# A change to a kernel

A Trainium2 kernel in raw Bass. Each change is traced through the code before it is run; then its result is given, and at the end why.

## The inputs

From the reference program:

~~~python
kernel_name = 'mk_conv_attn_hybrid_d2_conv_nhwc512_r4_d98976'
~~~

The reference program's inputs, by name, type and shape:

~~~text
x: float32 [16, 32, 32, 128]
L0_conv_qkv_w: float32 [384, 128]
L0_conv_q_bias: float32 [128]
L0_conv_v_bias: float32 [128]
L0_conv_logit_scale: float32 [16, 1, 1]
L0_conv_cpb_w1: float32 [128, 2]
L0_conv_cpb_b1: float32 [128]
L0_conv_cpb_w2: float32 [16, 128]
L0_conv_proj_w: float32 [128, 128]
L0_conv_proj_b: float32 [128]
L0_conv_norm1_g: float32 [128]
L0_conv_norm1_b: float32 [128]
L0_conv_fc1_w: float32 [512, 128]
L0_conv_fc1_b: float32 [512]
L0_conv_fc2_w: float32 [128, 512]
L0_conv_fc2_b: float32 [128]
L0_conv_norm2_g: float32 [128]
L0_conv_norm2_b: float32 [128]
L1_attn_Wqkv: float32 [128, 384]
L1_attn_Wout: float32 [128, 128]
L1_attn_bout: float32 [128]
L1_attn_conv_w: float32 [33, 1, 2, 16]
L1_ffn_gate_w: float32 [8, 128]
L1_ffn_gate_b: float32 [8]
L1_ffn_sw1: float32 [2, 512, 128]
L1_ffn_sb1: float32 [2, 512]
L1_ffn_sw2: float32 [2, 128, 512]
L1_ffn_sb2: float32 [2, 128]
L1_ffn_rw1: float32 [8, 512, 128]
L1_ffn_rb1: float32 [8, 512]
L1_ffn_rw2: float32 [8, 128, 512]
L1_ffn_rb2: float32 [8, 128]
~~~

## The kernel

This version passes the check below. Parts that the changes do not touch are left out, as marked.

~~~python
from contextlib import ExitStack
import math
import numpy as np
import concourse.bass as bass
from concourse import mybir
F32 = mybir.dt.float32
F16 = mybir.dt.float16
ALU = mybir.AluOpType
ACT = mybir.ActivationFunctionType
X = mybir.AxisListType.X
C = 128
P = 128
HW = 32
WS, SS = 8, 4
N = WS * WS
T = HW * HW
NP = T // P
NH, HD = 16, 8
# ... lines 19 to 25 left out
WSCALE = 64.0
# ... lines 27 to 32 left out
    def __init__(self, sem, per, by=1):
        self.sem, self.per, self.by = sem, per, by
    def at(self, turn, n):
        return turn * (self.per * self.by) + n * self.by
def window_constants():
# ... lines 38 to 46 left out
    for hs in (slice(0, -WS), slice(-WS, -SS), slice(-SS, None)):
        for ws in (slice(0, -WS), slice(-WS, -SS), slice(-SS, None)):
# ... lines 49 to 51 left out
    keys = np.zeros((4, 32, 4, 4, N), np.float16)
    queries[:, :, :, 12] = 1.0
    for kind in range(4):
        wy, half = (3 if kind >= 2 else 0), kind % 2
        for i in range(4):
            keys[:, i, kind, i, :] = -1.0
        for w in range(2):
            m = img[8 * wy + y, 8 * (2 * half + w) + x]
# ... lines 60 to 65 left out
    return rel, queries.reshape(P, 4, P), keys.reshape(P, 4, 4, N), y, x
def build(nc, NB, A, out):
    _, _, _, KY, KX = window_constants()
    with ExitStack() as ctx:
        def sb(name, shape, dt=F32):
            return ctx.enter_context(nc.sbuf_tensor(name, shape, dt))
# ... lines 72 to 81 left out
        x1d = nc.dram_tensor("x1_dram", [NB, T, C], F32).ap()
        mid = nc.dram_tensor("mid_dram", [NB, T, C], F32).ap()
        res = nc.dram_tensor("res_dram", [NB, T, C], F32).ap()
        psum = ctx.enter_context(nc.psum_tensor("psum", [P, 8 * 512], F32))
        def apart(eng):
            eng.sem_inc(s_apart, 1)
        def banks(i, n):
            return psum[:, 512 * i:512 * (i + n)]
        def bank(i):
            return banks(i, 1)
        ident = sb("ident", [P, P])
        ident16 = sb("ident16", [P, P], F16)
        w1hi = sb("w1hi", [P, NX, F], F16)
        w1lo = sb("w1lo", [P, NX, F], F16)
        w2hi = sb("w2hi", [P, NX, FC, C], F16)
        w2lo = sb("w2lo", [P, NX, FC, C], F16)
# ... lines 98 to 106 left out
        tri16 = sb("tri16", [P, P], F16)
        ones16 = sb("ones16", [P, P], F16)
        run16 = sb("run16", [P, NE], F16)
        ebase = sb("ebase", [P, NE])
        rconst = sb("rconst", [P, 18 + NR + 32])
        rid16 = sb("rid16", [P, 4], F16)
        xs = nc.dram_tensor("xs_dram", [(NE * RJ + 1) * TG, 2 * C], F16).ap()
# ... lines 114 to 117 left out
        def phase_setup(c1, W):
            with ExitStack() as c2:
                def sb(name, shape, dt=F32):
                    return c2.enter_context(nc.sbuf_tensor(name, shape, dt))
                def keep(name, shape, dt=F32):
                    W[name] = c1.enter_context(nc.sbuf_tensor(name, shape, dt))
                    return W[name]
                wqkT = keep("wqkT", [P, 3 * C])
                projT = keep("projT", [P, C])
                g1, be1, g2, be2 = (keep(n, [P, C]) for n in ("g1", "be1", "g2", "be2"))
                f1hi = keep("f1hi", [P, F], F16)
                f1lo = keep("f1lo", [P, F], F16)
                f1b = keep("f1b", [P, FC])
                f2T = keep("f2T", [P, FC, C])
                qb2 = keep("qb2", [64, 2 * C], F16)
                pb2 = keep("pb2", [64, C], F16)
                fb2 = keep("fb2", [64, C], F16)
                msk = keep("msk", [P, 4])
                eps = keep("eps", [P, NP])
                mx2 = keep("mx2", [P, 4, P], F16)
# ... lines 138 to 143 stand in the diff
                f1T = sb("f1T", [P, F])
                b16 = sb("b16", [64, 4 * C], F16)
                ls = sb("ls", [P, 1])
                vbcol = sb("vbcol", [P, P])
                cpw1 = sb("cpw1", [2, P])
# ... lines 149 to 153 left out
                sig = sb("sig", [P, N, NH])
                cm = sb("cm", [P, 4, C])
                loads = [(ident, "ident"), (ident16, "ident16"), (wqkv2, "wqkv2"), (wout, "wout"), (ones16, "ones16"),
                         (gw, "gw"), (gb, "gb"), (headmask, "headmask"), (b1, "b1"),
                         (wqkT, "wqkT"), (qb, "qb"), (projT, "projT"), (projb, "projb"), (vbcol, "vbcol"),
                         (g1, "g1"), (be1, "be1"), (g2, "g2"), (be2, "be2"), (f1T, "f1T"), (f1b, "f1b"),
                         (f2T, "f2T"), (f2b, "f2b"), (ls, "ls"), (cpw1, "cpw1"), (cpb1, "cpb1"), (cpw2, "cpw2"),
                         (rel, "rel"), (msk, "headcol"), (mx2, "mx2"), (selk, "selk")]
# ... lines 162 to 167 left out
                s_ve = sem("s_ve")
                s_po = sem("s_po")
                s_rel = sem("s_rel")
                with nc.Block() as block:
# ... lines 172 to 177 left out
                        sp.dma_start(cm[:, 2, :], A["wvT"]).then_inc(s_load, 16)
                        sp.dma_start(stage[:], A["w1"]).then_inc(s_w, 16)
                        sp.wait_ge(s_wdone, 2)
                        sp.dma_start(stage[:], A["w2"]).then_inc(s_w, 16)
                    @block.gpsimd
# ... lines 183 to 189 stand in the diff
                            gp.wait_ge(s_po, n)
                            gp.memset(vd[64 * k:64 * k + 64, :, :, :, k, HD:HD + 1].rearrange("p u a h d -> p (u a h) d"), 1.0)\
                                .then_inc(s_po, 1)
                            n += 1
                        gp.wait_ge(s_po, n)
# ... lines 195 to 198 left out
                    def _(ac):
                        ac.wait_ge(s_ve, 1)
# ... lines 201 to 209 left out
                        ac.activation(wvc[:], bank(3)[:, 0:C], ACT.Copy).then_inc(s_ac, 1)
                        ac.wait_ge(s_ac, 4)
                        for k in range(2):
                            half = slice(64 * k, 64 * k + 64)
                            ac.activation(rpbx[half].rearrange("q h n -> q n h"),
                                          sig[half].rearrange("q n (h k) -> q n h k", k=2)[:, :, :, k], ACT.Exp, scale=16.0)\
                                .then_inc(s_ac, 1)
                    @block.vector
                    def _(ve):
                        ve.wait_ge(s_load, LOADED)
                        ve.tensor_scalar(ls[:], ls[:], math.log(100.0), None, ALU.min).then_inc(s_ve, 1)
                        ve.tensor_tensor(cm[:, 0, :], cm[:, 0, :], cm[:, 1, :], ALU.mult).then_inc(s_ve, 1)
                        ve.wait_ge(s_pe, 4)
                        ve.tensor_copy(cm[:, 3, :], bank(4)[:, 0:C]).then_inc(s_ve, 1)
                        ve.tensor_tensor(projb[:], projb[:], bank(5)[:, 0:C], ALU.add).then_inc(s_ve, 1)
                        n = 4
                        ve.wait_ge(s_ac, 1)
                        ve.tensor_scalar(msk[:], msk[:], ls[:, 0:1], None, ALU.mult).then_inc(s_ve, 1)
                        n += 1
                        ve.wait_ge(s_ve, 4)
                        ve.wait_ge(s_po, 7)
                        for dst, src, at, w in ((qb2, qb, 0, 2 * C), (pb2, projb, 2 * C, C), (fb2, f2b, 3 * C, C)):
                            ve.tensor_copy(b16[:, at:at + w], src[0:64, :]).then_inc(s_ve, 1)
                            ve.tensor_copy(dst[0:1, :], src[0:1, :]).then_inc(s_ve, 1)
                            n += 2
                            ve.wait_ge(s_ve, n)
                            ve.tensor_tensor(dst[32:33, :], src[32:33, :], b16[32:33, at:at + w], ALU.subtract).then_inc(s_ve, 1)
                            n += 1
                        ve.tensor_scalar(f1hi[:], f1T[:], WSCALE, None, ALU.mult).then_inc(s_ve, 1)
                        n += 1
# ... lines 240 to 245 stand in the diff
                            src = stage[:]
                            hi2 = hi[:].rearrange("p a b -> p (a b)") if not which else hi[:].rearrange("p a b c -> p (a b c)")
                            lo2 = lo[:].rearrange("p a b -> p (a b)") if not which else lo[:].rearrange("p a b c -> p (a b c)")
                            ve.tensor_scalar(hi2, src, WSCALE, None, ALU.mult).then_inc(s_wdone, 1)
                            wd += 1
                            ve.wait_ge(s_wdone, wd)
                            ve.scalar_tensor_tensor(out=lo2, in0=src, scalar=WSCALE, in1=hi2, op0=ALU.mult,
                                                    op1=ALU.subtract).then_inc(s_wdone, 1)
                            wd += 1
                    @block.tensor
                    def _(pe):
# ... lines 257 to 259 left out
                        for m in range(N):
                            ky, kx = int(KY[m]), int(KX[m])
                            for half in range(2):
                                for c in range(2):
                                    w = relx[:, 7 - kx + 4 * c, 7 - ky:15 - ky, :].rearrange("q a b -> q (a b)")
                                    i = pe.matmul(bank(1 + m // 32)[64 * half + 32 * c:64 * half + 32 * c + 32,
# ... lines 266 to 268 left out
                        pe.wait_ge(s_ve, 2)
                        pe.matmul(bank(4)[:, 0:C], cm[:, 0, :], wout[:], start=True, stop=True)
                        pe.matmul(bank(5)[:, 0:C], vbcol[:], projT[:], start=True, stop=True).then_inc(s_pe, 2)
                        pe.wait_ge(s_ve, 4)
                        pe.matmul(bank(3)[:, 0:C], cm[:, 2, :], cm[:, 3, :], start=True, stop=True).then_inc(s_pe, 1)
        def phase_attention(c1, W):
# ... lines 275 to 284 stand in the diff
            lg = sb("lg", [P, 4 * NH])
            rsq = sb("rsq", [P, 2, 4 * NH])
            kT = sb("kT", [P, 2, 2, P])
            qm = sb("qm", [P, 2, 2, 2, 2, 2, N])
            mT = sb("mT", [P, 2, P], F16)
            pT = sb("pT", [P, 2, 4, 2, 2 * N])
# ... lines 291 to 300 left out
            bias = rpbx[:].rearrange("p (j g) n -> p j (g n)", j=4)
            heads_out = bank(7)[:, 0:NH * (HD + 1)].rearrange("q (h d) -> q h d", d=HD + 1)
            psig = lambda name, per=1, by=1: signal("w_" + name, per, by)
            x_in = [psig(f"x_in{r}", 2, 16) for r in range(2)]
            stored = [psig(f"stored{p}", 1, 16) for p in range(2 * NP)]
            (s_ps, mx_ok, mT_ps, mT_ok, t_ps, pe_ok, o_ps, pd_ok, rs_ok, on_ok, onT_ps, onT_ok, v_ps, v_ok, pj_ps, st_ok, mv_ok, h_ok, ve_ok, rstd_ok,
# ... lines 307 to 314 stand in the diff
                def __init__(self, b, p):
                    if isinstance(b, int):
                        b, p = b + p // NP, p % NP
                    else:
                        b, p = (b + p // NP if p // NP else b), p % NP
                    self.b, self.p = b, p
                    self.u, self.odd, self.r = p // 2, p % 2, b % 2
                def real(self):
                    return not isinstance(self.b, int) or 0 <= self.b < NB
                def __add__(self, d):
                    return Pair(self.b, self.p + d)
                def __sub__(self, d):
                    return self + -d
                def kind(self):
                    return (2 if self.p >= 6 else 0) + self.odd
            def met(eng, s, q, n=1):
                if q.real():
                    eng.wait_ge(s.sem, (s.per * s.by) * NP * q.b + s.by * (s.per * q.p + n))
            def unit(eng, s, q, n=1):
                if q.real():
                    eng.wait_ge(s.sem, (s.per * s.by) * (NP // 2) * q.b + s.by * (s.per * q.u + n))
            PIECES = [4] * 6 + [8] * 2
            def landed(eng, q):
                if q.real():
                    eng.wait_ge(x_in[q.r].sem, x_in[q.r].at(q.b // 2 + 1, 0))
# ... lines 340 to 342 left out
            def pieces(q, dram):
                img = dram[q.b].rearrange("(y x) c -> y x c", y=HW)
                wy = q.p // 2
                for w in range(2):
                    for ch in range(2):
                        x0 = (WS * (2 * (q.p % 2) + w) + 4 * ch + SS) % HW
                        q0 = 64 * w + 32 * ch
                        if wy < 3:
                            yield q0, 32, img[8 * wy + SS:8 * wy + SS + 8, x0:x0 + 4, :]
                        else:
# ... lines 353 to 367 stand in the diff
                    load(0)
                    load(1)
                    def beat(s):
                        n = s + 12
                        if n.p == 0 and n.real() and n.b >= 2:
                            load(n.b)
                        q = s - 2
                        if q.real():
                            met(sp, x1_ok, q)
                            apart(sp)
# ... lines 378 to 380 left out
                    for p in range(2 * NP):
                        written(sp, Pair(NB - 2, p))
                @block.gpsimd
                def _(gp):
                    def beat(s):
                        q = s + 4
                        if q.real():
                            landed(gp, q)
                            written(gp, q - 16)
                            gp.tensor_tensor(x1[:, q.r, q.p, :], xw[:, q.r, q.p, :], be1[:], ALU.add).then_inc(xb_ok.sem, 1)
                        if s.real():
                            met(gp, pr_ok, s)
                            p = pT[:, s.odd, 0:2]
                            e = bias[:, 0:2].unsqueeze(2).to_broadcast([P, 2, 2, 2 * N])
                            gp.tensor_tensor(p, p, e, ALU.mult).then_inc(pe_ok.sem, 1)
                        q = s - 2
                        if q.real():
                            k = q.p % 4
                            met(gp, mv_ok, q)
                            apart(gp)
                            gp.tensor_tensor(rstd[:, k:k + 1], mv[:, k, 1:2], eps[:, 0:1], ALU.add).then_inc(ve_ok.sem, 1)
                            met(gp, ve_ok, q)
                            gp.tensor_tensor(rstd[:, k:k + 1], rstd[:, k:k + 1], nhalf[:, 0:1], ALU.pow)\
                                .then_inc(rstd_ok.sem, 1)
                            met(gp, rstd_ok, q)
                            met(gp, xb_ok, q)
                            met(gp, h_ok, q)
                            apart(gp)
# ... lines 409 to 414 stand in the diff
                    def masked(q, g):
                        if q.real():
                            ac.activation(qm[:, q.u % 2, :, g % 2, :, g // 2, :],
                                          bank(4)[:, 0:2 * P].rearrange("p (a w t) -> p a w t", a=2, w=2), ACT.Copy, scale=msk[:, g:g + 1]).then_inc(qm_ok.sem, 1)
                    def turned_out(q):
                        if q.real():
                            met(ac, onT_ps, q)
                            met(ac, pj_ps, q - 2)
                            ac.activation(onT[:, q.odd, :], bank(6)[:, 0:P], ACT.Copy).then_inc(onT_ok.sem, 1)
                    def turned_maxima(q):
                        if q.real():
                            met(ac, mT_ps, q)
                            met(ac, t_ps, q - 2)
                            ac.activation(mT[:, q.odd, :], bank(7)[:, 448:512].bitcast(F16), ACT.Copy).then_inc(mT_ok.sem, 1)
                    def exponential(q):
                        if q.real():
                            met(ac, t_ps, q)
                            met(ac, o_ps, q - 2)
                            for f in range(2):
                                ac.activation(pT[:, q.odd, 2 * f:2 * f + 2].rearrange("p j w n -> p j (w n)"), turned[:, 2 * f:2 * f + 2],
                                              ACT.Exp).then_inc(pr_ok.sem, 1)
                    def even(s):
                        q = s + 2
                        if q.real():
                            unit(ac, tr_ps, q)
                            met(ac, t_ps, q - 3)
                            ac.activation(kT[:, q.u % 2].rearrange("p a t -> p (a t)"), bank(4)[:, 2 * P:4 * P], ACT.Copy)\
                                .then_inc(kT_ok.sem, 1)
# ... lines 443 to 449 left out
                    def odd(s):
                        turned_out(s - 2)
                        q = s + 3
                        if q.real():
                            unit(ac, newton, q)
                            unit(ac, qn_ok, q - 2)
                            ac.activation(lg[:], nrm[:], ACT.Ln).then_inc(ln_ok.sem, 1)
                            unit(ac, ln_ok, q)
                            ac.activation(rsq[:, 0, :], lg[:], ACT.Exp, scale=-0.5).then_inc(seed_ok.sem, 1)
                        turned_maxima(s + 1)
                        q = s + 5
                        if q.real():
                            unit(ac, qk_ps, q)
                            unit(ac, tr_ps, q - 4)
                            ac.activation(qk[:, q.u % 2].rearrange("p a k c -> p (a k c)"), bank(4), ACT.Copy)\
                                .then_inc(qk_ok.sem, 1)
                        exponential(s)
                        if q.real():
                            unit(ac, qk_ok, q)
                            unit(ac, ss_ok, q - 2)
                            ac.activation(sq[:], qk[:, q.u % 2].rearrange("p a k c -> p (a k c)"), ACT.Square)\
                                .then_inc(sq_ok.sem, 1)
                        q = s + 3
                        if q.real():
                            unit(ac, v_ps, q)
                            met(ac, o_ps, q - 7)
# ... lines 476 to 483 stand in the diff
                def _(ve):
                    def beat(s):
                        q = s - 2
                        if q.real():
                            met(ve, o_ps, q)
                            ve.reciprocal(rs[:], heads_out[:, :, HD]).then_inc(rs_ok.sem, 1)
                            met(ve, rs_ok, q)
                            met(ve, onT_ps, q - 2)
                            ve.tensor_tensor(on[:, q.odd, :].rearrange("p (h d) -> p h d", d=HD), heads_out[:, :, 0:HD],
                                             rs[:].unsqueeze(2).to_broadcast([P, NH, HD]), ALU.mult).then_inc(on_ok.sem, 1)
                        q = s + 1
                        if q.real():
                            met(ve, s_ps, q)
                            met(ve, mT_ps, q - 2)
                            ve.tensor_reduce(mx2[:, q.kind(), :].rearrange("p (j r) -> p j r", j=4)[:, :, 0:4],
                                             heads.rearrange("q j (g m) -> q j g m", g=4), X, ALU.max).then_inc(mx_ok.sem, 1)
                        q = s - 1
                        if q.real():
                            met(ve, pr_ok, q, 2)
                            p = pT[:, q.odd, 2:4]
                            e = bias[:, 2:4].unsqueeze(2).to_broadcast([P, 2, 2, 2 * N])
                            ve.tensor_tensor(p, p, e, ALU.mult).then_inc(pd_ok.sem, 1)
                        def done(q, i, n):
                            i.then_inc(newton.sem, 1)
                            unit(ve, newton, q, n)
                        y0, t = rsq[:, 0, :], rsq[:, 1, :]
                        q = s + 4
                        if not s.odd and q.real():
                            unit(ve, sq_ok, q)
# ... lines 513 to 519 stand in the diff
                            done(q, ve.tensor_tensor(t, y0, y0, ALU.mult), 2)
                            done(q, ve.scalar_tensor_tensor(out=t, in0=t, scalar=-0.5, in1=nrm[:], op0=ALU.mult, op1=ALU.mult), 3)
                            done(q, ve.scalar_tensor_tensor(out=y0, in0=t, scalar=1.5, in1=y0, op0=ALU.add, op1=ALU.mult), 4)
                            q3 = qk[:, q.u % 2].rearrange("p a k (h d) -> p (a k h) d", d=HD)
                            ve.tensor_tensor(q3, q3, y0.unsqueeze(2).to_broadcast([P, 4 * NH, HD]), ALU.mult)\
                                .then_inc(qn_ok.sem, 1)
                        q = s - 2
                        if q.real():
# ... lines 528 to 532 left out
                            apart(ve)
# ... lines 534 to 536 left out
                            ve.scalar_tensor_tensor(out=h1[:, q.odd, :], in0=y, scalar=mv[:, k, 0:1], in1=g1[:],
                                                    op0=ALU.subtract, op1=ALU.mult).then_inc(h_ok.sem, 1)
                    beats(ve, beat)
                @block.tensor
                def _(pe):
                    high = lambda a: a.bitcast(BF16).rearrange("p (n two) -> p n two", two=2)[:, :, 1]
                    def rows(j):
                        return slice(32 * j, 32 * j + 32)
                    def half(w):
                        return slice(64 * w, 64 * w + 64)
                    def scores(q):
                        unit(pe, kT_ok, q)
                        unit(pe, qm_ok, q, 4)
                        met(pe, pr_ok, q - 2, 2)
                        met(pe, mx_ok, q - 1)
                        for w in range(2):
                            for k in range(2):
                                for j in range(4):
                                    i = pe.matmul(bank(j)[:, 64 * (2 * w + k):64 * (2 * w + k) + 64],
                                                  high(qm[rows(j), q.u % 2, q.odd, k, w].rearrange("p g t -> p (g t)")),
                                                  high(kT[rows(j), q.u % 2, q.odd, half(w)]), start=True, stop=True)
                        i.then_inc(s_ps.sem, 1)
                    def turned_scores(q):
                        met(pe, mx_ok, q + 1)
                        met(pe, mT_ok, q)
                        for w in range(2):
                            for k in range(2):
                                for j in range(4):
                                    pe.matmul(bank(j)[half(k), 256 + P * w:256 + P * w + P], selk[rows(j), q.kind(), 2 * w + k, :],
                                              mT[rows(j), q.odd, :], start=(w == 0), stop=False, skip_group_check=True)
                        for w in range(2):
                            for k in range(2):
                                for j in range(4):
                                    i = pe.matmul(bank(j)[half(k), 256 + P * w:256 + P * w + P],
                                                  kT[rows(j), q.u % 2, q.odd, half(w)],
# ... lines 572 to 574 left out
                    def sums(q):
                        met(pe, pe_ok, q)
                        met(pe, pd_ok, q)
                        unit(pe, v_ok, q)
                        met(pe, on_ok, q - 1)
                        met(pe, mT_ok, q + 2)
                        for j in range(4):
                            for g in range(2):
                                for w in range(2):
                                    h = 2 * j + g
                                    i = pe.matmul(bank(7)[half(w), 2 * (HD + 1) * h:2 * (HD + 1) * (h + 1)],
                                                  pT[:, q.odd, j, w, N * g:N * g + N],
                                                  vd[:, q.u, 2 * q.odd + w, h].rearrange("p k d -> p (k d)"), start=True, stop=True)
# ... lines 588 to 593 left out
                    def project(q):
                        if q.real():
                            met(pe, onT_ok, q)
                            pe.matmul(bank(6)[:, P:2 * P], onT[:, q.odd, :], projT[:], start=True, stop=False)
                            pe.matmul(bank(6)[:, P:2 * P], ones16[0:64, :], pb2[:], start=False, stop=True)\
                                .then_inc(pj_ps.sem, 1)
                    def even(s):
                        q = s + 2
                        if q.real():
                            unit(pe, qn_ok, q)
                            unit(pe, qk_ok, q + 2)
                            for k in range(2):
                                for a in range(2):
                                    i = pe.transpose(bank(4)[:, P * (2 * k + a):P * (2 * k + a) + P], qk[:, q.u % 2, a, k, :],
                                                     ident[:])
                            i.then_inc(tr_ps.sem, 1)
# ... lines 610 to 635 stand in the diff
                            scores(s + 1)
                        if s.odd:
# ... lines 638 to 644 stand in the diff
                            met(pe, mT_ok, q - 1)
                            met(pe, on_ok, q - 3)
# ... lines 647 to 652 stand in the diff
                    beats(pe, beat)
        def phase_mlp(W):
            TURNS = NB // 2
            assert NB % 2 == 0
            with ExitStack() as c1:
                def sb(name, shape, dt=F32):
                    return c1.enter_context(nc.sbuf_tensor(name, shape, dt))
                f1hi, f1lo, f1b, f2T, fb2, g2, be2, eps = (W[k] for k in "f1hi f1lo f1b f2T fb2 g2 be2 eps".split())
                xm = sb("f_xm", [P, 4, 4, C])
                xh = sb("f_xh", [P, 2, 4 * P], F16)
                xl = sb("f_xl", [P, 2, 4 * P], F16)
# ... lines 664 to 670 left out
                tr_ps, hi_ok, lo_ok, ve_ok, rstd_ok, xb_ok = (
                    signal("f_" + k, 1) for k in "tr_ps hi_ok lo_ok ve_ok rstd_ok xb_ok".split())
                h_ps, gl_ok, o_ps, st_ok, mv_ok, g_ok, x_ok = (
                    signal("f_" + k, 4) for k in "h_ps gl_ok o_ps st_ok mv_ok g_ok x_ok".split())
# ... lines 675 to 678 left out
                    def real(self):
                        return not isinstance(self.g, int) or 0 <= self.g < TURNS
# ... lines 681 to 687 left out
                def met(eng, s, q, n=1):
                    if q.real():
                        eng.wait_ge(s.sem, (s.per * s.by * 4) * q.g + s.by * (s.per * q.k + n))
                def chunk(eng, s, q, f):
                    met(eng, s, q + f // FC, f % FC + 1)
                def landed(eng, q):
                    if q.real():
                        eng.wait_ge(x_in[q.k].sem, 16 * (q.g + 1))
# ... lines 696 to 705 left out
                with nc.Block() as block:
                    @block.sync
                    def _(sp):
                        def load(q):
                            if q.real():
                                p = q - 4
                                if p.real():
                                    sp.wait_ge(stored[p.k].sem, 16 * (p.g + 1))
                                    apart(sp)
                                sp.dma_start(xm[:, q.k], q.rows(x1d)).then_inc(x_in[q.k].sem, 16)
                        load(Group(0, 0))
                        def group(s):
                            load(s + 2)
                            q = s - 1
                            if q.real():
                                met(sp, x_ok, q, 4)
                                apart(sp)
# ... lines 723 to 727 left out
                    def _(gp):
                        def group(s):
                            if s.real():
                                landed(gp, s)
                                met(gp, tr_ps, s)
                                apart(gp)
# ... lines 734 to 736 left out
                            if q.real():
                                met(gp, mv_ok, q, 4)
                                apart(gp)
                                gp.tensor_tensor(rstd[:], mv[:, :, 1], eps[:, 0:4], ALU.add).then_inc(ve_ok.sem, 1)
                                met(gp, ve_ok, q)
                                apart(gp)
# ... lines 743 to 745 left out
                    def _(ac):
                        def group(s):
                            for f in range(FC):
                                if s.real():
                                    met(ac, h_ps, s, f + 1)
                                    chunk(ac, o_ps, s - 1, f)
                                    ac.activation(gl[:, f, :], bank(2 + f % 2), ACT.Gelu, bias=f1b[:, f:f + 1],
                                                  scale=1.0 / WSCALE).then_inc(gl_ok.sem, 1)
                                q = s + 1
                                if f == 1 and q.real():
                                    met(ac, tr_ps, q)
                                    met(ac, h_ps, q - 2, 4)
                                    ac.activation(xh[:, q.r, :], bank(q.r), ACT.Copy).then_inc(hi_ok.sem, 1)
                        groups(ac, group)
                    @block.vector
                    def _(ve):
                        def group(s):
# ... lines 763 to 766 left out
                            def tile_spread(t):
                                met(ve, st_ok, q, t + 1)
                                apart(ve)
                                ve.bn_aggr(mv[:, t, :], st[:, t, :]).then_inc(mv_ok.sem, 1)
                            def tile_centre(t):
                                met(ve, mv_ok, q, t + 1)
                                ve.scalar_tensor_tensor(out=h2[:, t, :], in0=bank(4 + q.r)[:, C * t:C * t + C],
                                                        scalar=mv[:, t, 0:1], in1=g2[:], op0=ALU.subtract, op1=ALU.mult)\
# ... lines 775 to 784 left out
                            if x.real():
                                met(ve, hi_ok, x)
                                met(ve, h_ps, x - 2, 4)
                                ve.tensor_tensor(xl[:, x.r, :], bank(x.r), xh[:, x.r, :], ALU.subtract).then_inc(lo_ok.sem, 1)
# ... lines 789 to 798 left out
                    def _(pe):
                        def turn(q):
                            if q.real():
                                landed(pe, q)
# ... lines 803 to 805 left out
                                i.then_inc(tr_ps.sem, 1)
                        def hidden(q, f):
                            q, f = q + f // FC, f % FC
                            if q.real():
# ... lines 810 to 814 left out
                                w = slice(f * P, f * P + P)
                                pe.matmul(b, f1hi[:, w], xh[:, q.r, :], start=True, stop=False)
                                pe.matmul(b, f1hi[:, w], xl[:, q.r, :], start=False, stop=False)
                                pe.matmul(b, f1lo[:, w], xh[:, q.r, :], start=False, stop=True).then_inc(h_ps.sem, 1)
                        def output(q, f):
                            if q.real():
                                if f == 0:
                                    met(pe, g_ok, q - 2, 4)
                                    pe.matmul(bank(4 + q.r), ones16[0:64, :], fb2[:].unsqueeze(1).to_broadcast([64, 4, C]),
# ... lines 824 to 836 left out
        def phase_landmarks(lnT, klA, xA, xTA, yA, stR, stC):
            assert NB % 2 == 0
            TURNS = NB // 2
            with ExitStack() as c1:
                def sb(name, shape, dt=F32):
                    return c1.enter_context(nc.sbuf_tensor(name, shape, dt))
# ... lines 843 to 866 left out
                lt_ps, lt_ok, kT_ps, kT_ok, v_ps, v_ok, bar_ok, r2_ok = (
# ... lines 868 to 877 left out
                    def real(self):
                        return not isinstance(self.g, int) or 0 <= self.g < TURNS
# ... lines 880 to 885 left out
                def met(eng, s, q, n=1):
                    if q.real():
                        eng.wait_ge(s.sem, (s.per * s.by * 8) * q.g + s.by * (s.per * q.k + n))
# ... lines 889 to 903 left out
                with nc.Block() as block:
# ... lines 905 to 927 left out
                    def _(ac):
                        def step(j):
# ... lines 930 to 944 left out
                            if stage == 0 and x.real():
                                known(ac, lnT_ok, x - 4)
                                known(ac, v_ps, x - 4, 2)
                                for u in range(2):
                                    known(ac, lt_ps, x, u + 1)
                                    ac.activation(lt[:, 512 * u:512 * u + 512], bank(7), ACT.Copy).then_inc(lt_ok.sem, 1)
                            if stage in (1, 2) and x.real():
# ... lines 952 to 954 left out
                                ac.activation(kT[x.odd][:, 512 * u:512 * u + 512], bank(7), ACT.Copy).then_inc(kT_ok.sem, 1)
                            if stage == 1 and y.real():
                                known(ac, xT_ps, y)
                                ac.activation(xTA[:, y.image(), :], bank(7)[0:LM, :], ACT.Copy).then_inc(xT_ok.sem, 1)
                        steps(ac, step)
                    @block.vector
                    def _(ve):
                        def step(j):
# ... lines 963 to 995 left out
                            if stage == 3 and z.real():
                                known(ve, rstd_ok, z)
                                for t in range(NP):
                                    ve.tensor_scalar(t_in[:, t, :], t_in[:, t, :], mv[:, t, 0:1], rstd[:, t:t + 1],
                                                     ALU.subtract, ALU.mult).then_inc(xn_ok.sem, 1)
# ... lines 1001 to 1043 left out
                    def _(pe):
                        def step(j):
# ... lines 1046 to 1054 left out
                            def values(u):
# ... lines 1056 to 1058 left out
                                i.then_inc(v_ps.sem, 1)
# ... lines 1060 to 1127 left out
        def phase_pinv(xA, xTA, yA, zA, stR, stC):
            G = min(4, NB)
            with ExitStack() as c1:
                def sb(name, shape, dt=F32):
                    return c1.enter_context(nc.sbuf_tensor(name, shape, dt))
# ... lines 1133 to 1164 left out
                with nc.Block() as block:
# ... lines 1166 to 1179 left out
                    def _(ac):
                        def bring(g):
                            for i in range(G):
                                if not first(g):
                                    ac.wait_ge(prod.sem, prod.at(g - 1, i + 1))
                                ac.activation(xts[:, i, :], xTA[:, g * G + i, :], ACT.Copy).then_inc(xt_in.sem, 1)
# ... lines 1186 to 1191 left out
                    def _(ve):
# ... lines 1193 to 1210 left out
                        def group(g):
                            def ident_minus(i, k, n):
# ... lines 1213 to 1217 left out
                                else:
                                    ve.tensor_tensor(tm[:, i], eye, ps, ALU.subtract).then_inc(t_ok.sem, 1)
# ... lines 1220 to 1223 left out
                            for i in range(G):
                                ve.wait_ge(a_ok.sem, a_ok.at(g, i + 1))
                                ve.tensor_tensor(tm[:, i], i64[:, 0, :].unsqueeze(1).to_broadcast([P, 4, LM]),
                                                 ay[:, i, :, 0:LM], ALU.subtract).then_inc(t_ok.sem, 1)
# ... lines 1228 to 1246 left out
                    def _(pe):
# ... lines 1248 to 1253 left out
                        def group(g):
# ... lines 1255 to 1260 left out
                            half = lambda k: slice(64 * k, 64 * k + 64)
# ... lines 1262 to 1293 left out
        def phase_mix(lnT, klA, zA, posA, wts):
            assert NB % 2 == 0
            TURNS = NB // 2
            with ExitStack() as c1:
                def sb(name, shape, dt=F32):
                    return c1.enter_context(nc.sbuf_tensor(name, shape, dt))
# ... lines 1300 to 1319 left out
                xh = sb("m_xh", [P, T], F16)
# ... lines 1321 to 1368 left out
                    def real(self):
                        return not isinstance(self.g, int) or 0 <= self.g < TURNS
# ... lines 1371 to 1376 left out
                def met(eng, s, q):
                    if q.real():
                        eng.wait_ge(s.sem, (s.by * 16) * q.g + s.by * (q.k + 1))
# ... lines 1380 to 1395 left out
                with nc.Block() as block:
                    @block.sync
                    def _(sp):
# ... lines 1399 to 1415 left out
                        sp.wait_ge(stored.sem, stored.at(NB, 0))
                    @block.gpsimd
                    def _(gp):
# ... lines 1419 to 1422 left out
                        for k in range(2):
                            for half in range(2):
                                gp.wait_ge(zd_set, n)
                                gp.memset(zd[k][64 * half:64 * half + 64, :, half, AD:AD + 1], 1.0).then_inc(zd_set, 1)
# ... lines 1427 to 1430 left out
                        def step(j):
# ... lines 1432 to 1466 left out
                            if j.t == 5 and y.real():
                                known(gp, hi_ok, y, 2)
                                gp.tensor_copy(x16[:, y.image(), 0:T], xh[:]).then_inc(keep_ok.sem, 1)
# ... lines 1470 to 1484 left out
                    def _(ac):
                        def step(j):
# ... lines 1487 to 1493 left out
                            if q.real():
                                met(ac, onT_ps, q)
                                met(ac, w_ps, q - 2)
                                ac.activation(onT[:, q.r, :], bank(0)[:, 0:P], ACT.Copy).then_inc(onT_ok.sem, 1)
# ... lines 1498 to 1506 left out
                            if j.t == 1 and x.real():
                                met(ac, w_ps, j - 2)
                                ac.activation(lt[x.odd][:], lnT[:, x.image(), :], ACT.Copy).then_inc(lt_in.sem, 1)
# ... lines 1510 to 1514 left out
                            if j.t == 3 and y.real():
# ... lines 1516 to 1518 left out
                                for u in range(2):
                                    known(ac, xf_ps, y, u + 1)
                                    s = slice(512 * u, 512 * u + 512)
                                    ac.activation(xf[:, s], bank((1, 7)[u]), ACT.Copy).then_inc(xf_ok.sem, 1)
                                    ac.activation(xh[:, s], bank((1, 7)[u]), ACT.Copy).then_inc(hi_ok.sem, 1)
# ... lines 1524 to 1528 left out
                    def _(ve):
# ... lines 1530 to 1532 left out
                        def soft(q):
# ... lines 1534 to 1538 left out
                            ve.tensor_tensor(e1[:, q.r], s, m1[:, q.r, :].unsqueeze(2).to_broadcast([P, AH, LM]),
                                             ALU.subtract).then_inc(d_ok.sem, 1)
# ... lines 1541 to 1627 left out
                        def step(j):
# ... lines 1629 to 1655 left out
                            if j.t == 2 and y.real():
                                known(ve, rstd_ok, y)
                                known(ve, xtok_ok, y - NP)
                                for t in range(NP):
                                    ve.tensor_scalar(xn[:, t, :], t2[y.odd][:, t, :], mv[:, t, 0:1], rstd[:, t:t + 1],
                                                     ALU.subtract, ALU.mult).then_inc(xn_ok.sem, 1)
                            if j.t == 5 and y.real():
# ... lines 1663 to 1665 left out
                                ve.tensor_tensor(x16[:, y.image(), T:2 * T], xf[:], xh[:], ALU.subtract).then_inc(lo_ok.sem, 1)
# ... lines 1667 to 1766 left out
        def phase_experts(lnT, posA, wts):
# ... lines 1768 to 1770 left out
            with ExitStack() as c1:
                def sb(name, shape, dt=F32):
                    return c1.enter_context(nc.sbuf_tensor(name, shape, dt))
# ... lines 1774 to 1797 left out
                cnt_ps, slot_ps, tab_ps, zero_ok, pad_ok, tab_ok = (
                    sem("e_" + k) for k in "cnt_ps slot_ps tab_ps zero_ok pad_ok tab_ok".split())
# ... lines 1800 to 1804 left out
                h_ps, g_ok, hi_a, hi_v, lo_ok, y_ps = (sem("e_" + k) for k in "h_ps g_ok hi_a hi_v lo_ok y_ps".split())
# ... lines 1806 to 1825 left out
                with nc.Block() as block:
# ... lines 1827 to 1904 left out
                    def _(ve):
# ... lines 1906 to 1952 left out
                        def keep(s):
                            ve.wait_ge(y_ps, FC * (s + 1))
                            if s >= 2:
                                ve.wait_ge(y_out[s % 2], 16 * (s // 2))
                            ve.tensor_scalar(yo[:, s % 2].rearrange("p t c -> p (t c)"), bank(4 + s % 2), 1.0 / WSCALE, None,
                                             ALU.mult).then_inc(yo_ok, 1)
# ... lines 1959 to 2003 left out
                    def _(pe):
                        pe.matmul(bank(6)[:, 0:NE], ones16[:], run16[:], start=True, stop=True).then_inc(cnt_ps, 1)
# ... lines 2006 to 2065 left out
        with ExitStack() as first:
            W = {}
# ... lines 2068 to 2076 left out
        with ExitStack() as c2:
            def sb2(name, shape):
                return c2.enter_context(nc.sbuf_tensor(name, shape, F32))
# ... lines 2080 to 2096 left out
    I = {k: np.asarray(v) for k, v in inp.items()}
# ... lines 2098 to 2146 left out
def kernel(**inputs):
# ... lines 2148 to 2153 left out
    NB = arrays["in_x"].shape[0]
# ... lines 2155 to 2158 left out
~~~

## The check

Each version is built for the chip and then run in the instruction-level simulator with its race detector on. The run must end, and the outputs must be finite and agree with the reference within bounds. A version can fail by a data race, a semaphore race, a deadlock, NaN or inf, wrong values, a read of memory that it has not written, or a refusal by the build. The simulator fills memory that was never written with NaN and refuses most reads of bytes that still belong to an earlier tile. The race detector takes semaphore waits and drains, with what follows from them, as order. Queue order serves between TensorE's matmuls and transposes, except in the row-tile case below; on another engine it does not order a compute instruction's write after an earlier compute instruction's read, whatever the distance. It also counts as data races, when nothing orders them, two engines on one PSUM bank and 32-partition quadrant, reads included; two matmuls from different row tiles of one tiling mode into one bank and quadrant; and two Pool instructions in which different Q7 cores both read or both write the same 16 partitions, the cores being counted from each operand's start partition. A wait on an engine's compute instruction covers its earlier compute instructions. Most reads of SBUF or PSUM bytes last written under another tensor's name are refused, padding included.

## Change 1, to the kernel above

~~~diff
--- before.py
+++ after.py
@@ -138,6 +138,9 @@
                 selk = keep("selk", [P, 4, 4, N], F16)
                 rpbx = keep("rpbx", [P, NH // 2, N])
                 vd = keep("vd", [P, 4, 4, NH // 2, 2, HD + 1])
+                whi = keep("whi", [P, 3 * C], F16)
+                wlo = keep("wlo", [P, 3 * C], F16)
+                lift = keep("lift", [64, P], F16)
                 qb = sb("qb", [P, 2 * C])
                 projb = sb("projb", [P, C])
                 f2b = sb("f2b", [P, C])
@@ -183,7 +186,7 @@
                     def _(gp):
                         n = 0
                         for t, value in ((nhalf, -0.5), (ones1, 1.0), (eps, 1e-5), (vd, 0.0), (qb2, 0.0),
-                                         (pb2, 0.0), (fb2, 0.0)):
+                                         (pb2, 0.0), (fb2, 0.0), (lift, WSCALE)):
                             gp.memset(t[:], value).then_inc(s_po, 1)
                             n += 1
                         for k in range(2):
@@ -240,6 +243,11 @@
                         ve.wait_ge(s_ve, n)
                         ve.scalar_tensor_tensor(out=f1lo[:], in0=f1T[:], scalar=WSCALE, in1=f1hi[:], op0=ALU.mult,
                                                 op1=ALU.subtract).then_inc(s_ve, 1)
+                        ve.tensor_scalar(whi[:], wqkT[:], WSCALE, None, ALU.mult).then_inc(s_ve, 1)
+                        n += 2
+                        ve.wait_ge(s_ve, n)
+                        ve.scalar_tensor_tensor(out=wlo[:], in0=wqkT[:], scalar=WSCALE, in1=whi[:], op0=ALU.mult,
+                                                op1=ALU.subtract).then_inc(s_ve, 1)
                         wd = 0
                         for which, (hi, lo) in enumerate(((w1hi, w1lo), (w2hi, w2lo))):
                             ve.wait_ge(s_w, 16 * which + 16)
@@ -275,10 +283,12 @@
             BF16 = mybir.dt.bfloat16
             def sb(name, shape, dt=F32):
                 return c1.enter_context(nc.sbuf_tensor(name, shape, dt))
-            wqkT, projT, g1, be1, qb2, pb2, msk, eps, mx2, selk, rpbx, vd = (
-                W[k] for k in "wqkT projT g1 be1 qb2 pb2 msk eps mx2 selk rpbx vd".split())
+            projT, g1, be1, qb2, pb2, msk, eps, mx2, selk, rpbx, vd, whi, wlo, lift = (
+                W[k] for k in "projT g1 be1 qb2 pb2 msk eps mx2 selk rpbx vd whi wlo lift".split())
             xw = sb("xw", [P, 2, NP, C])
             xT = sb("xT", [P, 2, 2 * NP, N])
+            xh = sb("xh", [P, 2, 4, N], F16)
+            xl = sb("xl", [P, 2, 4, N], F16)
             qk = sb("qk", [P, 2, 2, 2, C])
             sq = sb("sq", [P, 4 * C])
             nrm = sb("nrm", [P, 4 * NH])
@@ -307,8 +317,8 @@
              xb_ok, x1_ok, hr_ok) = (psig(k) for k in (
                  "s_ps mx_ok mT_ps mT_ok t_ps pe_ok o_ps pd_ok rs_ok on_ok onT_ps onT_ok v_ps v_ok pj_ps st_ok mv_ok h_ok ve_ok rstd_ok "
                  "xb_ok x1_ok hr_ok").split())
-            qk_ps, qk_ok, sq_ok, ss_ok, ln_ok, seed_ok, qn_ok, tr_ps, kT_ok = (
-                psig(k) for k in "qk_ps qk_ok sq_ok ss_ok ln_ok seed_ok qn_ok tr_ps kT_ok".split())
+            xh_ok, xl_ok, qk_ps, qk_ok, sq_ok, ss_ok, ln_ok, seed_ok, qn_ok, tr_ps, kT_ok = (
+                psig(k) for k in "xh_ok xl_ok qk_ps qk_ok sq_ok ss_ok ln_ok seed_ok qn_ok tr_ps kT_ok".split())
             pr_ok = psig("pr_ok", 2)
             qm_ok, newton = psig("qm_ok", 4), psig("newton", 4)
             class Pair:
@@ -353,15 +363,15 @@
                             yield q0, 16, img[28:32, x0:x0 + 4, :]
                             yield q0 + 16, 16, img[0:4, x0:x0 + 4, :]
             def beats(eng, body):
-                for s in range(-5, NP * NB + 4):
+                for s in range(-7, NP * NB + 4):
                     body(Pair(0, s))
             with nc.Block() as block:
                 @block.sync
                 def _(sp):
                     def load(b):
                         met(sp, xb_ok, Pair(b - 2, 7))
-                        unit(sp, v_ps, Pair(b - 2, 6))
-                        unit(sp, qk_ps, Pair(b - 2, 6))
+                        unit(sp, xh_ok, Pair(b - 2, 6))
+                        unit(sp, xl_ok, Pair(b - 2, 6))
                         apart(sp)
                         sp.dma_start(xT[:, b % 2], A["xT"][b]).then_inc(x_in[b % 2].sem, 16)
                         sp.dma_start(xw[:, b % 2], A["x"][b]).then_inc(x_in[b % 2].sem, 16)
@@ -409,6 +419,14 @@
                             gp.tensor_tensor(h1[:, q.odd, :], h1[:, q.odd, :], rstd[:, k:k + 1].to_broadcast([P, C]), ALU.mult)                                .then_inc(hr_ok.sem, 1)
                             met(gp, hr_ok, q)
                             gp.tensor_tensor(x1[:, q.r, q.p, :], x1[:, q.r, q.p, :], h1[:, q.odd, :], ALU.add).then_inc(x1_ok.sem, 1)
+                        q = s + 6
+                        if not s.odd and q.real():
+                            unit(gp, xh_ok, q)
+                            unit(gp, qk_ps, q - 4)
+                            unit(gp, v_ps, q - 4)
+                            apart(gp)
+                            gp.tensor_tensor(xl[:, q.u % 2], xT[:, q.r, 2 * q.p:2 * q.p + 4], xh[:, q.u % 2], ALU.subtract)\
+                                .then_inc(xl_ok.sem, 1)
                     beats(gp, beat)
                 @block.scalar
                 def _(ac):
@@ -476,8 +494,15 @@
                             for k in range(2):
                                 half = slice(64 * k, 64 * k + 64)
                                 i = ac.activation(vd[half, q.u, :, :, k, 0:HD],
-                                                  bank(5)[half, 0:256].rearrange("p (w h d) -> p w h d", w=4, d=HD), ACT.Copy)
+                                                  bank(5)[half, 0:256].rearrange("p (w h d) -> p w h d", w=4, d=HD), ACT.Copy,
+                                                  scale=1.0 / WSCALE)
                             i.then_inc(v_ok.sem, 1)
+                        q = s + 7
+                        if q.real():
+                            landed(ac, q)
+                            unit(ac, qk_ps, q - 4)
+                            unit(ac, v_ps, q - 4)
+                            ac.activation(xh[:, q.u % 2], xT[:, q.r, 2 * q.p:2 * q.p + 4], ACT.Copy).then_inc(xh_ok.sem, 1)
                     ac.preload_act_table_set("natural_log_exp_and_others")
                     beats(ac, lambda s: odd(s) if s.odd else even(s))
                 @block.vector
@@ -513,7 +538,7 @@
                             ve.tensor_reduce(nrm[:], sq[:].rearrange("q (h d) -> q h d", d=HD), X, ALU.add)\
                                 .then_inc(ss_ok.sem, 1)
                             unit(ve, ss_ok, q)
-                            done(q, ve.tensor_scalar(nrm[:], nrm[:], 1e-24, None, ALU.max), 1)
+                            done(q, ve.tensor_scalar(nrm[:], nrm[:], 1e-24 * WSCALE ** 2, None, ALU.max), 1)
                         q = s + 3
                         if s.odd and q.real():
                             unit(ve, seed_ok, q)
@@ -610,26 +635,32 @@
                         out_first(s - 2)
                         q = s + 4
                         if q.real():
-                            landed(pe, q)
                             unit(pe, v_ok, q - 2)
                             for w in range(4):
                                 for k in range(2):
-                                    i = pe.matmul(bank(5)[half(k), N * w:N * w + N], xT[:, q.r, 2 * q.p + w, :],
-                                                  wqkT[:, 2 * C + 64 * k:2 * C + 64 * k + 64], start=True, stop=True)
+                                    o = bank(5)[half(k), N * w:N * w + N]
+                                    v = slice(2 * C + 64 * k, 2 * C + 64 * k + 64)
+                                    pe.matmul(o, xh[:, q.u % 2, w, :], whi[:, v], start=True, stop=False)
+                                    pe.matmul(o, xh[:, q.u % 2, w, :], wlo[:, v], start=False, stop=False)
+                                    i = pe.matmul(o, xl[:, q.u % 2, w, :], whi[:, v], start=False, stop=True)
                             i.then_inc(v_ps.sem, 1)
                     def odd(s):
                         out_first(s - 2)
                         q = s + 5
                         if q.real():
-                            landed(pe, q)
+                            unit(pe, xh_ok, q)
+                            unit(pe, xl_ok, q)
                             unit(pe, qk_ok, q - 2)
                             unit(pe, kT_ok, q - 4)
                             unit(pe, qm_ok, q - 4, 4)
                             for a in range(2):
                                 o = bank(4)[:, 2 * C * a:2 * C * a + 2 * C]
-                                x = xT[:, q.r, 2 * q.p + 2 * a:2 * q.p + 2 * a + 2].rearrange("p w t -> p (w t)")
-                                pe.matmul(o, x, wqkT[:, 0:2 * C], start=True, stop=False)
-                                i = pe.matmul(o, ones16[0:64, :], qb2[:], start=False, stop=True)
+                                h = xh[:, q.u % 2, 2 * a:2 * a + 2].rearrange("p w t -> p (w t)")
+                                l = xl[:, q.u % 2, 2 * a:2 * a + 2].rearrange("p w t -> p (w t)")
+                                pe.matmul(o, h, whi[:, 0:2 * C], start=True, stop=False)
+                                pe.matmul(o, h, wlo[:, 0:2 * C], start=False, stop=False)
+                                pe.matmul(o, l, whi[:, 0:2 * C], start=False, stop=False)
+                                i = pe.matmul(o, lift[:], qb2[:], start=False, stop=True)
                             i.then_inc(qk_ps.sem, 1)
                     def beat(s):
                         if (s + 1).real():
@@ -638,7 +669,6 @@
                             odd(s)
                         else:
                             even(s)
-                        project(s - 2)
                         q = s + 1
                         if q.real():
                             met(pe, mx_ok, q)
@@ -647,6 +677,7 @@
                             pe.transpose(bank(7)[:, 448:512].bitcast(F16), mx2[:, q.kind(), :], ident16[:]).then_inc(mT_ps.sem, 1)
                         if s.real():
                             turned_scores(s)
+                        project(s - 2)
                         q = s - 1
                         if q.real():
                             sums(q)
~~~

### Trace

1. Hunks in order.
- a) New SBUF tensors `whi`, `wlo` (F16 [P,384]) and `lift` (F16 [64,P]).
- b) The Pool memset list gains `lift`, so `s_po` gains one increment.
- c) Vector setup writes `whi`, `wlo`; `s_ve` count `n += 2`.
- d) New `xh`, `xl` (F16 [P,2,4,N]), semaphores `xh_ok`, `xl_ok`.
- e) `beats` starts at -7.
- f) `load` waits on `xh_ok`, `xl_ok` in place of `v_ps`, `qk_ps`.
- g) Pool writes `xl`; ScalarE writes `xh`; the `vd` copy and the `nrm` floor are rescaled.
- h) PE matmuls into banks 5 and 4 read `xh`, `xl`, `whi`, `wlo`, `lift`; `landed(pe, q)` is dropped twice.
- i) `project(s - 2)` (bank 6) moves after the bank 7 transpose and `turned_scores(s)`.

2. Setup, `s_po`. The memsets give counts 1 to 7 as before and `lift` gives 8. `ve.wait_ge(s_po, 7)` needs `qb2`, `pb2`, `fb2` (5, 6, 7) and still names the `fb2` memset. The Pool's own waits use `n`, which becomes 8, 9, 10. Lines 195 to 198 are left out. `lift` is first read in `phase_attention`, a later block.

3. Setup, `s_ve`. Four increments, then `msk` gives 5. Three loop trips of 3 give 14, `f1hi` gives 15, waited. `f1lo` is 16 and `whi` is 17; `n += 2` gives 17, so `wlo` reads `whi` only after it completes. `wqkT` was loaded before `ve.wait_ge(s_load, LOADED)`. The PE waits at 2 and 4 lie below the new increments.

4. Counts of `xh_ok`, `xl_ok`. `unit` waits for 4·b + u + 1, called unit number U+1 with U = 4b+u. ScalarE writes at odd s with q = s+7: s=-7 gives U=0, s=-5 gives U=1, s=1 gives `Pair(1,0)`, U=4. Pool writes at even s with q = s+6: s=-6 gives U=0. `Pair(0,-7)` is b=-1, p=1, so parity holds. One increment per unit on each, with the last at q = 8·NB-2, inside the range.

5. Do the two extra beats start anything else? At s=-7 and -6 the pairs s+5, s+4, s+3 have b=-1 and are not real. On SP, n = s+12 is 5 and 6, with p≠0. The extra beats run only the new instructions.

6. ScalarE write of `xh` slot U%2. It reads `xT` after `landed(ac, q)`. The earlier readers of that slot belong to unit U-2 (q-4): PE in bank 4 and bank 5, covered by `unit(ac, qk_ps, q - 4)` and `unit(ac, v_ps, q - 4)`. The Pool also read it, for `xl(U-2)`. No direct wait exists, but PE did `unit(pe, xl_ok, q)` before the matmuls that raise `qk_ps(U-2)`, so that read is ordered through the chain. For U=0,1, q-4 is not real and the slot is fresh.

7. Pool write of `xl`. `unit(gp, xh_ok, q)` orders the `xh` read, and through ScalarE's `landed` the `xT` read. `qk_ps` and `v_ps` of q-4 cover the old PE readers. All operands are SBUF, start at partition 0 and span 128 partitions, so each Q7 core keeps its 16 partitions. The neighbouring Pool instructions touch `x1`, `h1`, `pT`, `rstd`, none shared. The instruction mixes an F32 input with F16 input and output; the Trainium skill's "GPSIMD Engine Reference" says the elementwise path computes in fp32, and states no dtype refusal. No printed line shows such a mix in Pool arithmetic, so legality at build stays a residual risk.

8. PE reads. `odd(s)`, q = s+5, waits for `xh_ok` and `xl_ok` of U. `even(s+1)`, q = s+1+4, is the same pair and has no such waits, but follows in the PE stream after those waits: U=0 at s=-5 then s=-4. The dropped `landed(pe, q)` guarded `xT`, which PE no longer reads in the printed lines.

9. Reload of `xT`. `load(b)` overwrites `xT[:, b % 2]`, read now by ScalarE and Pool for image b-2. `unit(sp, xh_ok, Pair(b - 2, 6))` is 4(b-2)+4, the last unit; likewise `xl_ok`. `xw` keeps `met(sp, xb_ok, Pair(b - 2, 7))`. The removed waits served PE reads that are gone.

10. Deadlock from new waits? With q the unit's pair: `xh` is made at ScalarE beat q-7, `xl` at Pool beat q-6, consumed at PE beat q-5. `xh` needs `qk_ps(q-4)` (PE beat q-9) and `v_ps(q-4)` (PE beat q-8). `load(b)` sits at SP beat 8b-12 and needs `xh` (beat 8b-17), `xl` (8b-16), `xb_ok` (8b-13). ScalarE needs the landing at beat 8b-7. SP reaches beat 8b-12 after `x1_ok` of pairs up to 8b-15, made at Pool beat 8b-13. Pool's `xl` at beat s follows its wait on `pr_ok(s)` and `h_ok(s-2)`, same beat; PE needs `xl` at beat s+1. Every new edge points to an earlier beat.

11. Moved `project(s - 2)`: a cycle? Waiters of `pj_ps(s-2)`: Vector late in beat s (lines 528 to 532 left out) and ScalarE `turned_out` with `pj_ps(q - 2)` = s-4. PE must now pass, before `project`: `mx_ok(s+1)`, raised in Vector beat s before the `q = s - 2` tail; `mT_ok(s)`, ScalarE beat s-1; `on_ok(s-2)`, head of Vector beat s. None waits on `pj_ps(s-2)`. `project` itself needs `onT_ok(s-2)`: ScalarE `odd(s)` begins with it; the `even` position is left out, and `project` now waits later than before. `sums(s - 1)` needs `pd_ok(s-1)` and `mT_ok(s+1)`, both free of the projection.

12. Moved `project`: bank 6 conflict? ScalarE reads `bank(6)[:, 0:P]` before `onT_ok`, still waited. Vector reads the projection after `pj_ps`. The next bank 6 write is `out_first` in beat s+1, still after `project(s-2)` in PE order; its body is left out. Vector's read for pair s-3 is covered by `met(pe, mx_ok, q)` at q = s+1, raised in Vector beat s, which now precedes `project`. The move only adds order.

13. Accumulation bits. Bank 4: a=0 runs four matmuls to `stop=True` before a=1 starts; the Trainium skill's "PSUM — Partial Sum Buffer" says a start clears bits over the bank, not data, so a=0's finished sums survive. Bank 5: each (w,k) group of three completes before the next start. All operands are F16; `lift[:]` is [64,128] against `qb2` [64,256], output [128,256].

14. Values. Bank 4 holds 64·(x·w + bias): `lift` = 64 replaces ones, and rows of `qb2` other than 0 and 32 are zero. q and k are divided by their norms, so 64 cancels, with the floor scaled by 64². `vd` takes 1/64. The dropped `xl·wlo` term is near 2^-22 relative.

15. Space. Growth per partition: 768+768+256+1024+1024 = 3840 bytes; the total cannot be formed from the printed lines.

16. Weighing. No race, cycle or scale error follows from the printed lines. Residual risks are the mixed-dtype Pool instruction and space. The riskiest new access is ScalarE's overwrite of `xh` against the Pool's earlier read, closed by `unit(ac, qk_ps, q - 4)` through `unit(pe, xl_ok, q)`. The forecast is a pass.

Verdict before the run: it passes the check (chance of passing: 76 in 100).

### Result

The version failed with a data race.

~~~text
PsumBankConflict: PSUM bank conflict (core 0): PE WRITE(psum) and the earlier Activation READ(psum) both use PSUM bank 0, partitions 0-31, and nothing orders them: the earlier instruction is Activation instruction #1281 and engine PE is only synchronized with Activation instructions through #1280.
Prior Instruction I-6858 : ACT Activation wait:S[w_o_ps]>=125 out=[dt.float32@pT_set:[[2048, 128], [1, 512]]] in=[dt.float32@psum_set+256:[[4096, 128], [512, 2], [1, 256]], 0, 1, 0] func=ActivationFunctionType.Exp  update:S[w_pr_ok]++1
Current Instruction I-23597 :  PE Matmult wait:S[w_mT_ok]>=128 out=[dt.float32@psum_set+256:[[4096, 64], [1, 128]]] in=[dt.float16@mT_set+128:[[256, 32], [1, 128]], dt.float16@selk_set+768:[[1024, 32], [1, 64]]] start_tensor_calc=True stop_tensor_calc=False tile_size=(32, 64) tile_position=(0, 0) 
~~~

## Trying a fix

PE's write waits for `mT_ok` 128, so it is `turned_scores` for pair index 127; `selk` offset 768 is kind 3. ScalarE's read waits for `o_ps` 125, so it is the first half of `exponential` for index 126, reading bank 0 from column 256. Normally `scores(s + 1)` has waited for both `pr_ok` of s-1. If 127 is the last pair, as the missing order suggests, `(s + 1).real()` is false and that wait vanishes. The old `project(s - 2)` then waited for `onT_ok`, raised by ScalarE's `turned_out` in beat 127, after `exponential(126)`. The change moved it behind `turned_scores(s)`; `mT_ok` likely covers only ScalarE #1280. The repair must order both exponential reads first. A wait inside `turned_scores` names them directly and keeps the moved projection.

~~~diff
--- before.py
+++ after.py
@@ -583,4 +583,5 @@
                         i.then_inc(s_ps.sem, 1)
                     def turned_scores(q):
+                        met(pe, pr_ok, q - 1, 2)
                         met(pe, mx_ok, q + 1)
                         met(pe, mT_ok, q)
~~~

For pair 127 the new wait asks for `pr_ok` 254, covering both halves of `exponential(126)` and thus banks 0 to 3. Earlier beats already wait for that count in `scores(s + 1)`. No cycle arises: it needs `t_ps(126)` and `o_ps(124)`, both from earlier PE beats, and the increments for pair 127 follow this wait. No space is added. A hidden fault in the last beats or final values remains possible, but the printed waits cover bank 7 and bank 6, so a pass is likely. Chance of passing: 90 in 100.

The patched version passed the check.

The run confirms that the new wait for `pr_ok` closes the reported conflict; the patched version was not run on a chip. It cures the fault. In beats where `scores(s + 1)` ran, the same count was already waited for, so no overlap or part of the change is given up. The forecast's "the printed waits cover bank 7 and bank 6" is partly a guess, since the body of `out_first` is left out. That 127 is the last pair, and that `exponential(126)` runs in ScalarE's beat 126, are inferred from the report and the passing run: the value of `NB` and lines 443 to 449 are left out. The passing run shows no other place that needs mending.

## Why change 1 failed

The check and the Trainium skill's "PSUM — Partial Sum Buffer" give the deciding rule: accesses of two engines to one bank and quadrant must be ordered, by semaphore waits or drains and what follows from them. Before the change, the `onT_ok` wait inside `project(s - 2)` supplied it at the last pair. A chip could be harmed (not run): that page gives error 1004 and wrong reads, and the write hits columns being read.

The trace in hindsight. Step 12 went wrong with "The move only adds order." It examined bank 6 alone and assumed that `met(pe, onT_ok, q)` served only `project`. That wait also covers every earlier ScalarE instruction for everything behind it on PE. Step 11 tested the move only for cycles.

No step listed what orders the writes of `turned_scores` after the Exp reads of banks 0 to 3, and none followed PE's waits through the last beats. There the `q.real()` test in `met` also drops `met(pe, mx_ok, q + 1)` of `turned_scores`.

The same omission weakens step 12's cover "`met(pe, mx_ok, q)` at q = s+1", which is skipped once s+1 is not real; at those beats `onT_ok`, through `onT_ps` and `on_ok`, likely gives the order for bank 6. Step 16's "No race" follows from the gap at the last pair, while its forecast risks, the mixed-dtype Pool instruction and space, did not stop the patched version. The counts in steps 3, 4, 10 and 15 recount correctly.

To carry over. When a call that holds a wait moves later in an engine's stream, list the instructions it no longer precedes and find what orders each of their accesses. Do this on the last trips too, where waits under `real()` guards are skipped.
